# A change to a kernel

A Trainium2 kernel in Tile for eight cores. Each change is traced through the code before it is run; then its result is given, and at the end why.

## The inputs

From the reference program:

~~~python
kernel_name = 'mk_prb_d1_jaxref_r8_ab3586'
~~~

The reference program's inputs, by name, type and shape, before any split over the cores:

~~~text
L0_attn_input_seq_embs: bfloat16 [1, 2048, 256]
L0_attn_Wq: bfloat16 [256, 256]
L0_attn_Wk: bfloat16 [256, 256]
L0_attn_Wv: bfloat16 [256, 256]
L0_ffn_w_ln1: bfloat16 [256]
L0_ffn_wq: bfloat16 [256, 256]
L0_ffn_bq: bfloat16 [256]
L0_ffn_wk: bfloat16 [256, 256]
L0_ffn_bk: bfloat16 [256]
L0_ffn_wv: bfloat16 [256, 256]
L0_ffn_bv: bfloat16 [256]
L0_ffn_wo: bfloat16 [256, 256]
L0_ffn_w_ln2: bfloat16 [256]
L0_ffn_w_router: bfloat16 [256, 8]
L0_ffn_w_gate_e: bfloat16 [8, 256, 176]
L0_ffn_w_up_e: bfloat16 [8, 256, 176]
L0_ffn_w_down_e: bfloat16 [8, 176, 256]
L0_ffn_w_sh_gate: bfloat16 [256, 704]
L0_ffn_w_sh_up: bfloat16 [256, 704]
L0_ffn_w_sh_down: bfloat16 [704, 256]
L0_ffn_w_sh_eg: bfloat16 [256, 1]
~~~

## The kernel

This version passes the check below. Lines that stand in the diff are not repeated here, as marked.

~~~python
# ... lines 1 to 8 stand in the diff
I32 = mybir.dt.int32
A = mybir.AluOpType
# ... lines 11 to 39 stand in the diff
            if h < 15 - dp:
                mA[dp, h] = -30000.0
    cm = np.where(np.arange(128)[None, :] <= np.arange(128)[:, None], 0.0, -30000.0)
# ... lines 43 to 55 stand in the diff
    out = outs[0]
    I = {k.replace("L0_ffn_", "").replace("L0_attn_", "a_"): v[tuple([slice(None)] * len(v.shape))] for k, v in ins.items()}
# ... lines 58 to 111 stand in the diff
        sel9 = t_([9, 17 * 128], FH, "sel9")
        SP.dma_start(out=sel9[:], in_=C["sel9"][:, :])
        wg = t_([128, 2, 2112], BF, "wg")
        wu = t_([128, 2, 2112], BF, "wu")
        for w, ne, nsh in ((wg, "w_gate_e", "w_sh_gate"), (wu, "w_up_e", "w_sh_up")):
            for kt in range(2):
                SP.dma_start(out=w[:, kt, 0:1408].rearrange("p (e i) -> p e i", e=8),
                             in_=I[ne][:, 128 * kt:128 * kt + 128, :].rearrange("e p i -> p e i"))
            SP.dma_start(out=w[:, :, 1408:2112], in_=I[nsh].rearrange("(t p) i -> p t i", p=128))
        wd = t_([128, 17, 256], BF, "wd")
# ... lines 122 to 230 stand in the diff
            pmt = psm()
# ... lines 232 to 361 stand in the diff
            V.tensor_scalar(ss[:], ss[:], 1.0 / 256, 1e-6, A.mult, A.add)
            r2 = wk.tile([128, 1], F32, name="r2")
# ... lines 364 to 379 stand in the diff
            V.tensor_scalar(nl1[:], t8[:, 0:1], -1.0, None, A.mult)
# ... lines 381 to 423 stand in the diff
~~~

## The check

Each version is built for the chip and then run in the instruction-level simulator with its race detector on. The run must end, and the outputs must be finite and agree with the reference within bounds. A version can fail by a data race, a semaphore race, a deadlock, NaN or inf, wrong values, a read of memory that it has not written, or a refusal by the build. The simulator fills memory that was never written with NaN and refuses most reads of bytes that still belong to an earlier tile. Tile gives a tile its slot at its first write; tiles of one tag take their slots in the order in which the code first writes them, while other ready work may be reordered; a deadlock over slots is found when the kernel is built.

## Change 1, to the kernel above

~~~diff
--- before.py
+++ after.py
@@ -1,8 +1,9 @@
+import contextlib
 import numpy as np
 import ml_dtypes
 import concourse.bass as bass
+from concourse.kernels.custom_comms.mesh import tile_mesh_allgather_device
 from concourse import mybir
-from concourse.kernels.custom_comms.mesh import tile_mesh_allgather_device
 F32 = mybir.dt.float32
 BF = mybir.dt.bfloat16
 FH = mybir.dt.float16
@@ -11,29 +12,16 @@
 ACT = mybir.ActivationFunctionType
 AX = mybir.AxisListType
 RG = [list(range(8))]
-SHIFT = 30.0
+SHIFT = 73.0
 def input_shard_spec():
-    c8 = ("core_a", "core_b", "hbm")
-    return {
-        "L0_ffn_wq": (None, c8), "L0_ffn_wk": (None, c8), "L0_ffn_wv": (None, c8),
-        "L0_ffn_bq": (c8,), "L0_ffn_bk": (c8,), "L0_ffn_bv": (c8,),
-    }
+    return {}
 def _consts():
-    bf = ml_dtypes.bfloat16
     inv = 1.0 / 1000000.0 ** (np.arange(0, 16, 2, dtype=np.float64) / 16)
-    ang = np.arange(2048, dtype=np.float64)[None, :] * inv[:, None]
-    ang = np.concatenate([ang, ang], 0)
+    ang = np.arange(2048, dtype=np.float64)[:, None] * inv[None, :]
+    ang = np.concatenate([ang, ang], 1)
     cos, sin = np.cos(ang), np.sin(ang)
-    sgn = np.where(np.arange(16) < 8, -1.0, 1.0)[:, None]
-    grp = np.concatenate([cos, sin * sgn], 0)
-    tab = np.concatenate([grp * 0.25, grp * 0.25, grp, grp], 0)
-    selq = np.zeros((128, 128)); selk = np.zeros((128, 128))
-    for g in range(4):
-        h = g % 2
-        for d in range(16):
-            for cs in range(2):
-                selq[h * 32 + cs * 16 + d, 32 * g + 1 + d] = 1
-                selk[64 + h * 32 + cs * 16 + d, 32 * g + 1 + d] = 1
+    sgn = np.where(np.arange(16) < 8, -1.0, 1.0)[None, :]
+    rt = np.concatenate([cos * 0.25, sin * sgn * 0.25, cos, sin * sgn], 1)
     mA = np.zeros((16, 16))
     for dp in range(16):
         for h in range(16):
@@ -43,13 +31,10 @@
     sel9 = np.zeros((9, 17 * 128))
     for c in range(2112):
         sel9[min(c // 176, 8), c] = 1
-    onek = np.zeros((128, 1)); onek[::32] = 1
     return dict(
-        tab=tab.astype(np.float16),
-        ch=np.concatenate([np.eye(128), selq, selk, cm], 1).astype(np.float16),
-        cb=np.concatenate([np.eye(128), np.tile(mA.reshape(1, 256), (128, 1))], 1).astype(bf),
+        rt=rt.astype(np.float16),
+        ch=np.concatenate([np.eye(128), cm, np.tile(mA.reshape(1, 256), (128, 1))], 1).astype(np.float16),
         sel9=sel9.astype(np.float16),
-        onek=onek.astype(np.float32),
     )
 def kernel(tc, ins, outs):
     nc = tc.nc
@@ -58,54 +43,46 @@
     x = I["a_input_seq_embs"]
     C = {k: nc.inline_tensor(v, name="cst_" + k) for k, v in _consts().items()}
     V, S, G, T, SP = nc.vector, nc.scalar, nc.gpsimd, nc.tensor, nc.sync
-    import contextlib
     with contextlib.ExitStack() as st:
         sb = st.enter_context(tc.sbuf_pool(name="sb", bufs=1))
         wk = st.enter_context(tc.sbuf_pool(name="wk", bufs=2))
-        pp = st.enter_context(tc.sbuf_pool(name="pp", bufs=4))
-        ps_s = st.enter_context(tc.psum_pool(name="ps_s", bufs=2))
+        pp = st.enter_context(tc.sbuf_pool(name="pp", bufs=6))
+        ps_s = st.enter_context(tc.psum_pool(name="ps_s", bufs=3))
         ps_a = st.enter_context(tc.psum_pool(name="ps_a", bufs=1))
-        ps_m = st.enter_context(tc.psum_pool(name="ps_m", bufs=3))
+        ps_m = st.enter_context(tc.psum_pool(name="ps_m", bufs=1))
         def t_(shape, dt, name, pool=sb, **k):
             return pool.tile(shape, dt, name=name, **k)
         def psm(dt=F32, n=512):
             return ps_m.tile([128, n], dt, name="m", tag="m")
+        def pss(dt=F32, n=512):
+            return ps_s.tile([128, 2, n], dt, name="s", tag="s")
+        avb = ps_a.tile([128, 512], F32, name="avb")
+        av = avb[:, 0:256]
         pid = SP.partition_id()
-        xall = t_([128, 16, 256], BF, "xall")
-        xv = x[0].rearrange("(j p) c -> p j c", p=128)
-        SP.dma_start(out=xall[:, 0:4, :], in_=xv[:, 0:4, :])
+        xo = t_([128, 2, 256], BF, "xo")
+        rt = t_([128, 2, 64], FH, "rt")
+        xv = x[0].rearrange("(t n) c -> n t c", t=2)
+        SP.dma_start(out=xo[:], in_=xv[bass.ds(pid * 128, 128)])
+        rv = C["rt"][:, :].rearrange("(t n) c -> n t c", t=2)
+        SP.dma_start(out=rt[:], in_=rv[bass.ds(pid * 128, 128)])
         ch = t_([128, 512], FH, "ch")
         S.dma_start(out=ch[:], in_=C["ch"][:, :])
-        identh, selq, selk, cmask = (ch[:, 128 * i:128 * i + 128] for i in range(4))
-        wst = t_([128, 2, 3, 32], BF, "wst")
+        identh, cmask, maskA = ch[:, 0:128], ch[:, 128:256], ch[:, 256:512]
+        wst = t_([128, 2, 768], BF, "wst")
         for i, n in enumerate(["wq", "wk", "wv"]):
-            S.dma_start(out=wst[:, :, i, :], in_=I[n].rearrange("(t p) c -> p t c", p=128))
+            S.dma_start(out=wst[:, :, 256 * i:256 * i + 256], in_=I[n].rearrange("(t p) c -> p t c", p=128))
         wln1 = t_([128, 2], BF, "wln1")
         S.dma_start(out=wln1[:], in_=I["w_ln1"].rearrange("(t p) -> p t", p=128))
-        wln2 = t_([128, 2], BF, "wln2")
-        brow = t_([1, 96], BF, "brow")
+        bia = t_([128, 768], BF, "bia")
         for i, n in enumerate(["bq", "bk", "bv"]):
-            S.dma_start(out=brow[:, 32 * i:32 * i + 32], in_=I[n].unsqueeze(0))
-        onek = t_([128, 1], F32, "onek")
-        S.dma_start(out=onek[:], in_=C["onek"][:, :])
-        tab = t_([128, 2048], FH, "tab")
-        SP.dma_start(out=tab[:, 0:512], in_=C["tab"][:, 0:512])
-        for c in range(1, 4):
-            SP.dma_start(out=xall[:, 4 * c:4 * c + 4, :], in_=xv[:, 4 * c:4 * c + 4, :])
-        SP.dma_start(out=tab[:, 512:2048], in_=C["tab"][:, 512:2048])
-        xo = t_([128, 2, 256], BF, "xo")
-        for c in range(4):
-            SP.dma_start(out=xo[(c % 2) * 64:(c % 2) * 64 + 64, c // 2, :],
-                         in_=x[0, bass.ds(pid * 64 + 512 * c, 64), :])
-        cb = t_([128, 384], BF, "cb")
-        SP.dma_start(out=cb[:], in_=C["cb"][:, :])
-        identb, maskA = cb[:, 0:128], cb[:, 128:384]
+            SP.dma_start(out=bia[:, 256 * i:256 * i + 256], in_=I[n].unsqueeze(0).to_broadcast([128, 256]))
         wA = t_([128, 3, 2, 256], BF, "wA")
         for i, n in enumerate(["a_Wq", "a_Wk", "a_Wv"]):
             SP.dma_start(out=wA[:, i, :, :], in_=I[n].rearrange("(t p) c -> p t c", p=128))
+        wo = t_([128, 2, 256], BF, "wo")
+        SP.dma_start(out=wo[:], in_=I["wo"].rearrange("(s p) c -> p s c", p=128))
+        wln2 = t_([128, 2], BF, "wln2")
         SP.dma_start(out=wln2[:], in_=I["w_ln2"].rearrange("(t p) -> p t", p=128))
-        wo = t_([32, 8, 256], BF, "wo")
-        SP.dma_start(out=wo[:], in_=I["wo"].rearrange("(s p) c -> p s c", p=32))
         wr = t_([128, 2, 9], BF, "wr")
         SP.dma_start(out=wr[:, :, 0:8], in_=I["w_router"].rearrange("(t p) e -> p t e", p=128))
         SP.dma_start(out=wr[:, :, 8:9], in_=I["w_sh_eg"].rearrange("(t p) e -> p t e", p=128))
@@ -122,109 +99,121 @@
         SP.dma_start(out=wd[:, 0:11, :], in_=I["w_down_e"].rearrange("e i h -> (e i) h").rearrange("(t p) h -> p t h", p=128))
         SP.dma_start(out=wd[:, 11:16, :], in_=I["w_sh_down"][0:640, :].rearrange("(t p) h -> p t h", p=128))
         SP.dma_start(out=wd[0:64, 16, :], in_=I["w_sh_down"][640:704, :])
-        vext = t_([128, 16, 2, 64], BF, "vext")
-        G.memset(vext[:], 1.0)
+        qa = [t_([128, 1024], FH, f"qa{t}") for t in range(2)]
+        ka = [t_([128, 1024], FH, f"ka{t}") for t in range(2)]
+        qf = [t_([128, 1024], FH, f"qf{t}") for t in range(2)]
+        vext = [t_([128, 8, 64], BF, f"vext{t}") for t in range(2)]
+        vsend = [t_([128, 8, 2, 32], BF, f"vsend{t}") for t in range(2)]
+        for t in range(2):
+            G.memset(qa[t][:], 0.0)
+            G.memset(ka[t][:], 0.0)
+            for g in range(4):
+                G.memset(ka[t][32 * g:32 * g + 1, :], 1.0)
+            G.memset(vsend[t][:, :, :, 16:32], 0.0)
+            G.memset(vsend[t][:, :, :, 16:17], 1.0)
         mt = t_([128, 16, 4, 32], FH, "mt")
         G.memset(mt[:], 0.0)
-        kpad = t_([128, 2, 272], BF, "kpad")
-        vpad = t_([128, 2, 272], BF, "vpad")
+        kpad = t_([128, 2, 272], FH, "kpad")
+        vpad = t_([128, 2, 272], FH, "vpad")
         G.memset(kpad[:], 0.0)
         G.memset(vpad[:], 0.0)
-        ones1 = t_([1, 128], BF, "ones1")
-        G.memset(ones1[:], 1.0)
-        w1 = t_([128, 2, 128], FH, "w1")
-        wv = t_([128, 2, 32], FH, "wv")
-        w1f = t_([128, 2], F32, "w1f")
-        V.tensor_copy(w1f[:], wln1[:])
-        for kt in range(2):
-            d = w1[:, kt, :].rearrange("p (q s e) -> p q s e", q=4, s=2)
-            s_ = wst[:, kt, 0:2, :].rearrange("p a b -> p (a b)").rearrange("p (q e) -> p q e", q=4)
-            sc = w1f[:, kt:kt + 1]
-            G.tensor_scalar(d[:, :, 0, :], s_, sc, None, A.mult)
-            G.tensor_scalar(d[:, :, 1, 0:8], s_[:, :, 8:16], sc, None, A.mult)
-            G.tensor_scalar(d[:, :, 1, 8:16], s_[:, :, 0:8], sc, None, A.mult)
-            G.tensor_scalar(wv[:, kt, :], wst[:, kt, 2, :], sc, None, A.mult)
-        b1 = t_([1, 128], BF, "b1")
-        bd = b1[:].rearrange("o (q s e) -> o q s e", q=4, s=2)
-        bs = brow[:, 0:64].rearrange("o (q e) -> o q e", q=4)
-        G.tensor_copy(bd[:, :, 0, :], bs)
-        G.tensor_copy(bd[:, :, 1, 0:8], bs[:, :, 8:16])
-        G.tensor_copy(bd[:, :, 1, 8:16], bs[:, :, 0:8])
-        bps = psm()
-        T.matmul(bps[:, 0:1], lhsT=b1[:], rhs=ones1[:, 0:1], start=True, stop=True)
-        T.matmul(bps[:, 32:64], lhsT=ones1[:], rhs=brow[:, 64:96], start=True, stop=True)
-        bqk = t_([128, 1], F32, "bqk")
-        bv = t_([128, 32], F32, "bv")
-        V.tensor_copy(bqk[:], bps[:, 0:1])
-        V.tensor_copy(bv[:], bps[:, 32:64])
         def rsqrt(y, v, shape, pool):
             i = pool.tile(shape, I32, name="rsi", tag="rsi")
             V.tensor_scalar(i[:], v.bitcast(I32), 1, None, A.logical_shift_right)
             V.tensor_scalar(y.bitcast(I32), i[:], -1.0, 1597463007.0, A.mult, A.add)
             a = pool.tile(shape, F32, name="rsa", tag="rsa")
-            for _ in range(3):
+            for _ in range(2):
                 V.tensor_tensor(out=a[:], in0=v, in1=y, op=A.mult)
                 V.scalar_tensor_tensor(out=a[:], in0=a[:], scalar=-0.5, in1=y, op0=A.mult, op1=A.mult)
                 V.scalar_tensor_tensor(out=y, in0=a[:], scalar=1.5, in1=y, op0=A.add, op1=A.mult)
-        def stats(src, n, pre):
-            s6 = wk.tile([128, n, 6], F32, name="s6" + pre)
-            mv = wk.tile([128, n, 2], F32, name="mv" + pre)
-            for j in range(n):
-                V.bn_stats(s6[:, j, :], src[:, j, :])
-                V.bn_aggr(mv[:, j, :], s6[:, j, :])
-            return mv
-        hT = t_([128, 2, 2048], FH, "hT")
-        qa = t_([128, 2048], FH, "qa")
-        qf = t_([128, 2048], FH, "qf")
-        ka = t_([128, 2048], FH, "ka")
-        def qkv(c):
-            sl = slice(512 * c, 512 * c + 512)
-            mv = stats(xall[:, 4 * c:4 * c + 4, :], 4, "")
-            vs = wk.tile([128, 4], F32, name="vs")
-            V.tensor_scalar(vs[:], mv[:, :, 1], 1.0 + 1e-6, 1e-11, A.mult, A.add)
-            r = wk.tile([128, 4], F32, name="r")
-            rsqrt(r[:], vs[:], [128, 4], wk)
-            h16 = wk.tile([128, 4, 256], FH, name="h16")
-            for j in range(4):
-                e = V if c == 0 else G
-                e.tensor_scalar(h16[:, j, :], xall[:, 4 * c + j, :], mv[:, j, 0:1], r[:, j:j + 1], A.subtract, A.mult)
-            pt = psm(FH, 1024)
-            ptv = pt[:].rearrange("p (k t) -> p k t", k=2)
-            for j in range(4):
-                for kt in range(2):
-                    T.transpose(ptv[:, kt, 128 * j:128 * j + 128], h16[:, j, 128 * kt:128 * kt + 128], identh)
-            V.tensor_copy(hT[:, :, sl], ptv)
-            pq = psm()
-            for kt in range(2):
-                T.matmul(pq[:], lhsT=w1[:, kt, :], rhs=hT[:, kt, sl], start=kt == 0, stop=kt == 1)
-            pv = psm()
-            for j in range(4):
-                for kt in range(2):
-                    T.matmul(pv[:, 32 * j:32 * j + 32], lhsT=hT[:, kt, 512 * c + 128 * j:512 * c + 128 * j + 128],
-                             rhs=wv[:, kt, :], start=kt == 0, stop=kt == 1)
-            u = wk.tile([128, 512], FH, name="u")
-            V.scalar_tensor_tensor(out=u[:], in0=pq[:], scalar=bqk[:], in1=tab[:, sl], op0=A.add, op1=A.mult)
-            pk = psm()
-            T.matmul(pk[:], lhsT=selk, rhs=u[:], start=True, stop=True)
-            V.tensor_scalar(ka[:, sl], pk[:], onek[:], None, A.add)
-            pqa = psm()
-            T.matmul(pqa[:], lhsT=selq, rhs=u[:], start=True, stop=True)
-            V.tensor_copy(qa[:, sl], pqa[:])
-            for dup in range(2):
-                V.tensor_tensor(out=vext[:, 4 * c:4 * c + 4, :, 16 * dup:16 * dup + 16],
-                                in0=pv[:, 0:128].rearrange("p (j h e) -> p j h e", j=4, h=2),
-                                in1=bv[:].rearrange("p (h e) -> p h e", h=2).unsqueeze(1).to_broadcast([128, 4, 2, 16]), op=A.add)
-            mx = ps_s.tile([128, 2, 512], F32, name="s", tag="s")
-            for j in range(4):
-                for h in range(2):
-                    first = c == 0 and j == 0
-                    if first:
-                        T.matmul(mx[:, h, 0:128], lhsT=identh, rhs=cmask, start=True, stop=False)
-                    T.matmul(mx[:, h, 128 * j:128 * j + 128],
-                             lhsT=qa[32 * h:32 * h + 32, 512 * c + 128 * j:512 * c + 128 * j + 128],
-                             rhs=ka[32 * h:32 * h + 32, 0:128], start=not first, stop=True, tile_position=(32 * h, 0))
+        s6 = t_([128, 2, 6], F32, "s6")
+        mv = t_([128, 2, 2], F32, "mv")
+        xc = t_([128, 2, 256], FH, "xc")
+        for t in range(2):
+            V.bn_stats(s6[:, t, :], xo[:, t, :])
+            V.bn_aggr(mv[:, t, :], s6[:, t, :])
+            V.tensor_scalar(xc[:, t, :], xo[:, t, :], mv[:, t, 0:1], None, A.subtract)
+        vs = t_([128, 2, 2], F32, "vs")
+        V.tensor_scalar(vs[:, 0, :], mv[:, :, 1], 1.0 + 1e-6, 1e-11, A.mult, A.add)
+        V.tensor_scalar(vs[:, 1, :], mv[:, :, 1], 1e-5, None, A.add)
+        sd = t_([128, 2, 2], F32, "sd")
+        S.activation(sd[:], vs[:], ACT.Sqrt)
+        rr = t_([128, 2, 2], F32, "rr")
+        V.reciprocal(rr[:], sd[:])
+        w1f = t_([128, 2], F32, "w1f")
+        G.tensor_copy(w1f[:], wln1[:])
+        w2f = t_([128, 2], F32, "w2f")
+        G.tensor_copy(w2f[:], wln2[:])
+        hT = t_([128, 2, 2, 128], FH, "hT")
+        for t in range(2):
+            pt = pss(FH, 1024)
+            for kt in range(2):
+                T.transpose(pt[:, kt, 0:128], xc[:, t, 128 * kt:128 * kt + 128], identh)
+            V.tensor_scalar(hT[:, t, 0, :], pt[:, 0, 0:128], w1f[:, 0:1], None, A.mult)
+            S.activation(hT[:, t, 1, :], pt[:, 1, 0:128], ACT.Copy, scale=w1f[:, 1:2])
+            pj = pss()
+            for kt in range(2):
+                T.matmul(pj[:, 0, :], lhsT=hT[:, t, kt, :], rhs=wst[:, kt, 0:512], start=kt == 0, stop=kt == 1)
+            for kt in range(2):
+                T.matmul(pj[:, 1, 0:256], lhsT=hT[:, t, kt, :], rhs=wst[:, kt, 512:768], start=kt == 0, stop=kt == 1)
+            qk = wk.tile([128, 2, 16, 16], FH, name="qk")
+            V.scalar_tensor_tensor(out=qk[:].rearrange("p x h d -> p (x h d)"), in0=pj[:, 0, :], scalar=rr[:, 0, t:t + 1],
+                                   in1=bia[:, 0:512], op0=A.mult, op1=A.add)
+            rtv = rt[:, t, :].rearrange("p (x s e) -> p x s e", x=2, s=2)
+            t1 = wk.tile([128, 2, 16, 16], FH, name="t1")
+            t2 = wk.tile([128, 2, 16, 16], FH, name="t2")
+            V.tensor_tensor(out=t1[:], in0=qk[:], in1=rtv[:, :, 0, :].unsqueeze(2).to_broadcast([128, 2, 16, 16]), op=A.mult)
+            for hf in range(2):
+                V.tensor_tensor(out=t2[:, :, :, 8 * hf:8 * hf + 8], in0=qk[:, :, :, 8 - 8 * hf:16 - 8 * hf],
+                                in1=rtv[:, :, 1, 8 * hf:8 * hf + 8].unsqueeze(2).to_broadcast([128, 2, 16, 8]), op=A.mult)
+            qkp = wk.tile([128, 2, 2, 8, 16], FH, name="qkp")
+            for x_ in range(2):
+                V.tensor_tensor(out=qkp[:, x_].rearrange("p e s d -> p s e d"),
+                                in0=t1[:, x_].rearrange("p (s e) d -> p s e d", e=2),
+                                in1=t2[:, x_].rearrange("p (s e) d -> p s e d", e=2), op=A.add)
+            pq = psm(FH, 1024)
+            for i in range(4):
+                T.transpose(pq[:, 128 * i:128 * i + 128], qkp[:, i // 2, i % 2].rearrange("p s d -> p (s d)"), identh)
+            qkT = t_([128, 4, 128], FH, f"qkT{t}")
+            S.activation(qkT[:].rearrange("p i n -> p (i n)"), pq[:, 0:512], ACT.Copy)
+            V.scalar_tensor_tensor(out=vsend[t][:, :, :, 0:16], in0=pj[:, 1, 0:256].rearrange("p (s h d) -> p s h d", s=8, h=2),
+                                   scalar=rr[:, 0, t:t + 1],
+                                   in1=bia[:, 512:768].rearrange("p (s h d) -> p s h d", s=8, h=2), op0=A.mult, op1=A.add)
+            with tc.collective(replica_groups=RG, shared_outs=[qa[t][:], ka[t][:], vext[t][:]], sems=2) as cc:
+                s1, s2 = cc.sems
+                n = 0
+                for i in range(4):
+                    dst = (qa, ka)[i // 2][t]
+                    for dup in range(2):
+                        g = 32 * (i % 2 + 2 * dup) + 1
+                        n += cc.remote_dma_broadcast_einops(dst[g:g + 16, :].rearrange("d (r n) -> d r n", r=8), qkT[:, i, :],
+                                                            remote_sem=s1, rearrange="R (S d) n -> S d R n")
+                n2 = cc.remote_dma_broadcast_einops(vext[t][:], vsend[t][:].rearrange("p s h f -> p s (h f)"),
+                                                    remote_sem=s2, rearrange="R p S f -> S p R f")
+                cc.wait_inc(s1, n, acquire=[qa[t][:], ka[t][:]])
+                cc.wait_inc(s2, n2, acquire=[vext[t][:]])
+        def prep(c):
+            t, lc = c // 2, 512 * (c % 2)
             m8 = wk.tile([128, 2, 4], F32, name="m8")
-            V.tensor_reduce(m8[:], mx[:].rearrange("p h (j k) -> p h j k", j=4), axis=AX.X, op=A.max, negate=True)
+            if c == 0:
+                for j in range(4):
+                    mx = pss()
+                    for h in range(2):
+                        q_ = qa[0][32 * h:32 * h + 32, 128 * j:128 * j + 128]
+                        T.matmul(mx[:, h, 128 * j:128 * j + 128], lhsT=identh, rhs=cmask, start=True, stop=False)
+                        T.matmul(mx[:, h, 128 * j:128 * j + 128], lhsT=q_, rhs=ka[0][32 * h:32 * h + 32, 128 * j:128 * j + 128],
+                                 start=False, stop=True, tile_position=(32 * h, 0))
+                        if j:
+                            T.matmul(mx[:, h, 0:128 * j], lhsT=q_, rhs=ka[0][32 * h:32 * h + 32, 0:128 * j],
+                                     start=True, stop=True, tile_position=(32 * h, 0))
+                    V.tensor_reduce(m8[:, :, j], mx[:, :, 0:128 * j + 128], axis=AX.X, op=A.max, negate=True)
+            else:
+                mx = pss()
+                for j in range(4):
+                    for h in range(2):
+                        T.matmul(mx[:, h, 128 * j:128 * j + 128], lhsT=qa[t][32 * h:32 * h + 32, lc + 128 * j:lc + 128 * j + 128],
+                                 rhs=ka[0][32 * h:32 * h + 32, 0:128], start=True, stop=True, tile_position=(32 * h, 0))
+                V.tensor_reduce(m8[:], mx[:].rearrange("p h (j k) -> p h j k", j=4), axis=AX.X, op=A.max, negate=True)
             for dup in range(2):
                 V.tensor_scalar(mt[:, 4 * c:4 * c + 4, 2 * dup:2 * dup + 2, 0].rearrange("p j h -> p h j"),
                                 m8[:], -SHIFT, None, A.add)
@@ -232,130 +221,153 @@
             for j in range(4):
                 T.matmul(pmt[:, 128 * j:128 * j + 128], lhsT=mt[:, 4 * c + j, :, :].rearrange("p g e -> p (g e)"),
                          rhs=identh, start=True, stop=True)
-            V.tensor_tensor(out=qf[:, sl], in0=pmt[:], in1=qa[:, sl], op=A.add)
-        ctx = t_([128, 4, 512], FH, "ctx")
-        def attn(c):
-            av = ps_a.tile([128, 512], F32, name="av", tag="av")
-            nkb = 4 * c + 4
-            for kb in range(nkb):
-                w0 = max(0, kb - 4 * c) * 128
-                s = ps_s.tile([128, 2, 512], F32, name="s", tag="s")
+            V.tensor_tensor(out=qf[t][:, lc:lc + 512], in0=pmt[:], in1=qa[t][:, lc:lc + 512], op=A.add)
+        csend = [t_([128, 8, 2, 32], F32, f"csend{t}") for t in range(2)]
+        crecv = [t_([128, 16, 32], F32, f"crecv{t}") for t in range(2)]
+        ptiles = {}
+        def scores(c, kb):
+            t, lc = c // 2, 512 * (c % 2)
+            w0 = max(0, kb - 4 * c) * 128
+            s = pss()
+            for h in range(2):
+                g = 32 * (h + 2 * (kb % 2))
+                T.matmul(s[:, h, w0:512], lhsT=ka[kb // 8][g:g + 32, 128 * (kb % 8):128 * (kb % 8) + 128],
+                         rhs=qf[t][g:g + 32, lc + w0:lc + 512], start=True, stop=True, tile_position=(g, 0))
+            return s
+        def expo(c, kb, s):
+            w0 = max(0, kb - 4 * c) * 128
+            p = pp.tile([128, 2, 512], BF, name="p")
+            S.activation(p[:, :, w0:512], s[:, :, w0:512], ACT.Exp)
+            if kb >= 4 * c:
+                G.affine_select(out=p[:, :, w0:w0 + 128], in_=p[:, :, w0:w0 + 128], pattern=[[0, 2], [1, 128]],
+                                compare_op=A.is_ge, fill=0.0, base=0, channel_multiplier=-1)
+            ptiles[c, kb] = p
+        def avm(c, kb):
+            b0 = max(0, kb - 4 * c)
+            p = ptiles.pop((c, kb))
+            for h in range(2):
+                for j in range(4):
+                    T.matmul(av[32 * j:32 * j + 32, 128 * h + 32 * b0:128 * h + 128].rearrange("p (b i) -> p b i", i=32),
+                             lhsT=vext[kb // 8][:, kb % 8, 32 * h:32 * h + 32],
+                             rhs=p[:, h, :].rearrange("k (b j i) -> k j b i", j=4, i=32)[:, j, b0:, :],
+                             start=kb == 0 and h == 0, stop=kb == 4 * c + 3 and h == 1, tile_position=(0, 32 * j))
+            if kb == 4 * c + 3:
                 for h in range(2):
-                    T.matmul(s[:, h, w0:512], lhsT=ka[32 * h:32 * h + 32, 128 * kb:128 * kb + 128],
-                             rhs=qf[32 * h:32 * h + 32, 512 * c + w0:512 * c + 512], start=True, stop=True,
-                             tile_position=(32 * h, 0))
-                p = pp.tile([128, 2, 512], BF, name="p")
-                S.activation(p[:, :, w0:512], s[:, :, w0:512], ACT.Exp)
-                if kb >= 4 * c:
-                    G.affine_select(out=p[:, :, w0:w0 + 128], in_=p[:, :, w0:w0 + 128], pattern=[[0, 2], [1, 128]],
-                                    compare_op=A.is_ge, fill=0.0, base=0, channel_multiplier=-1)
-                for h in range(2):
-                    T.matmul(av[64 * h:64 * h + 64, w0:512], lhsT=vext[:, kb, h, :], rhs=p[:, h, w0:512],
-                             start=kb == 0, stop=kb == nkb - 1, tile_position=(0, 64 * h))
-            rl = wk.tile([128, 512], F32, name="rl")
-            for h in range(2):
-                V.reciprocal(rl[64 * h:64 * h + 32, :], av[64 * h + 32:64 * h + 64, :])
-                V.tensor_tensor(out=ctx[64 * h:64 * h + 32, c, :], in0=av[64 * h:64 * h + 32, :],
-                                in1=rl[64 * h:64 * h + 32, :], op=A.mult)
-        qkv(0)
-        attn(0)
-        qkv(1)
-        attn(1)
-        qkv(2)
-        attn(2)
-        qkv(3)
-        attn(3)
-        mvo = stats(xo, 2, "o")
-        vo = sb.tile([128, 2], F32, name="vo")
-        V.tensor_scalar(vo[:], mvo[:, :, 1], 1e-5, None, A.add)
-        ro = sb.tile([128, 2], F32, name="ro")
-        rsqrt(ro[:], vo[:], [128, 2], sb)
+                    V.transpose(csend[c // 2][:, 4 * (c % 2):4 * (c % 2) + 4, h, :],
+                                av[:, 128 * h:128 * h + 128].rearrange("p (b e) -> p b e", e=32))
+                if c % 2 == 1:
+                    t = c // 2
+                    with tc.collective(replica_groups=RG, shared_outs=[crecv[t][:]], sems=1) as cc:
+                        (rs,) = cc.sems
+                        n = cc.remote_dma_broadcast_einops(crecv[t][:].rearrange("p (r h) f -> p r (h f)", h=2),
+                                                           csend[t][:].rearrange("p s h f -> p s (h f)"),
+                                                           remote_sem=rs, rearrange="R p S f -> S p R f")
+                        cc.wait_inc(rs, n, acquire=[crecv[t][:]])
         xn = t_([128, 2, 256], F32, "xn")
-        xnb = t_([128, 2, 256], BF, "xnb")
-        for t in range(2):
-            V.tensor_scalar(xn[:, t, :], xo[:, t, :], mvo[:, t, 0:1], ro[:, t:t + 1], A.subtract, A.mult)
-            V.tensor_copy(xnb[:, t, :], xn[:, t, :])
-        xnT = t_([128, 2, 256], BF, "xnT")
-        px = psm(BF, 1024)
-        pxv = px[:, 0:512].rearrange("p (k t) -> p k t", k=2)
-        for t in range(2):
-            for kt in range(2):
-                T.transpose(pxv[:, kt, 128 * t:128 * t + 128], xnb[:, t, 128 * kt:128 * kt + 128], identb)
-        V.tensor_copy(xnT[:], pxv)
+        xnb = t_([128, 2, 256], FH, "xnb")
+        xnT = t_([128, 2, 2, 128], FH, "xnT")
         waT = t_([128, 2, 3, 256], BF, "waT")
-        for i in range(3):
-            pw = psm(BF, 1024)
-            pwv = pw[:, 0:512].rearrange("p (k o) -> p k o", k=2)
-            for it in range(2):
-                for ot in range(2):
-                    T.transpose(pwv[:, it, 128 * ot:128 * ot + 128], wA[:, i, ot, 128 * it:128 * it + 128], identb)
-            for it in range(2):
-                V.tensor_copy(waT[:, it, i, :].rearrange("p (d h) -> p h d", d=16),
-                              pwv[:, it, :].rearrange("p (h d) -> p h d", h=16))
         base = t_([128, 2, 256], F32, "base")
-        def win(tl, t, outer, inner):
+        bx = t_([128, 2, 256], F32, "bx")
+        identb = t_([128, 128], BF, "identb")
+        G.tensor_copy(identb[:], identh)
+        def prepA():
+            for t in range(2):
+                V.tensor_scalar(xn[:, t, :], xo[:, t, :], mv[:, t, 0:1], rr[:, 1, t:t + 1], A.subtract, A.mult)
+                G.tensor_copy(xnb[:, t, :], xn[:, t, :])
+                yield
+            for i in range(3):
+                pw = psm(BF, 1024)
+                pwv = pw[:, 0:512].rearrange("p (k o) -> p k o", k=2)
+                for it in range(2):
+                    for ot in range(2):
+                        T.transpose(pwv[:, it, 128 * ot:128 * ot + 128], wA[:, i, ot, 128 * it:128 * it + 128], identb)
+                V.tensor_copy(waT[:, :, i, :].rearrange("p k (d h) -> p k h d", d=16),
+                              pwv.rearrange("p k (h d) -> p k h d", h=16))
+                yield
+            px = psm(FH, 1024)
+            pxv = px[:, 0:512].rearrange("p (t k n) -> p t k n", t=2, k=2)
+            for t in range(2):
+                for kt in range(2):
+                    T.transpose(pxv[:, t, kt, :], xnb[:, t, 128 * kt:128 * kt + 128], identh)
+            V.tensor_copy(xnT[:], pxv)
+            yield
+        def win(tl, t, outer, inner, d0, nd):
             b = tl[:, t, :]
-            return bass.AP(b.tensor, b.offset + 1, [b.ap[0], (outer, 16), (inner, 16), (1, 16)])
-        for t in range(2):
-            pa = ps_s.tile([128, 2, 512], F32, name="s", tag="s")
-            for it in range(2):
-                T.matmul(pa[:, 0, :], lhsT=xnT[:, it, 128 * t:128 * t + 128], rhs=waT[:, it, 0:2, :].rearrange("p a b -> p (a b)"),
-                         start=it == 0, stop=it == 1)
-                T.matmul(pa[:, 1, 0:256], lhsT=xnT[:, it, 128 * t:128 * t + 128], rhs=waT[:, it, 2, :],
-                         start=it == 0, stop=it == 1)
-            qA = wk.tile([128, 256], BF, name="qA")
-            V.tensor_copy(qA[:], pa[:, 0, 0:256])
-            V.tensor_copy(kpad[:, t, 16:272], pa[:, 0, 256:512])
-            V.tensor_copy(vpad[:, t, 16:272], pa[:, 1, 0:256])
-            prod = t_([128, 16, 16, 16], BF, "prod", wk)
-            V.tensor_tensor(out=prod[:], in0=qA[:].rearrange("p (d h) -> p d h", d=16).unsqueeze(2).to_broadcast([128, 16, 16, 16]),
-                            in1=win(kpad, t, 16, 1), op=A.mult)
-            pS = psm()
-            T.matmul(pS[:, 0:256], lhsT=identb, rhs=maskA, start=True, stop=False)
-            for d in range(16):
-                T.matmul(pS[:, 0:256], lhsT=identb, rhs=prod[:, d, :, :].rearrange("p a b -> p (a b)"), start=False, stop=d == 15)
+            return bass.AP(b.tensor, b.offset + 1 + d0 * outer, [b.ap[0], (outer, nd), (inner, 16), (1, 16)])
+        def branchA(t, eng):
+            qA = wk.tile([128, 256], FH, name="qA")
+            for i in range(3):
+                if i == 0:
+                    pa = psm()
+                if i == 2:
+                    pa = psm()
+                o = pa[:, 256 * (i % 2):256 * (i % 2) + 256]
+                for it in range(2):
+                    T.matmul(o, lhsT=xnT[:, t, it, :], rhs=waT[:, it, i, :], start=it == 0, stop=it == 1)
+                V.tensor_copy((qA[:], kpad[:, t, 16:272], vpad[:, t, 16:272])[i], o)
+                yield
+            prod = t_([128, 16, 16, 16], FH, "prod", wk)
+            hp = t_([128, 8, 16, 16], FH, "hp", wk)
+            def products(mk):
+                for d0 in range(0, 16, 4):
+                    eng.tensor_tensor(out=prod[:, d0:d0 + 4], in0=mk(d0)[0], in1=mk(d0)[1], op=A.mult)
+                    if d0 >= 8:
+                        V.tensor_tensor(out=hp[:, d0 - 8:d0 - 4], in0=prod[:, d0 - 8:d0 - 4], in1=prod[:, d0:d0 + 4], op=A.add)
+                    yield
+            qv = qA[:].rearrange("p (d h) -> p d h", d=16)
+            yield from products(lambda d0: (qv[:, d0:d0 + 4].unsqueeze(2).to_broadcast([128, 4, 16, 16]),
+                                            win(kpad, t, 16, 1, d0, 4)))
+            m2 = psm()[:, 0:256]
+            T.matmul(m2, lhsT=identh, rhs=maskA, start=True, stop=False)
+            for d in range(8):
+                T.matmul(m2, lhsT=identh, rhs=hp[:, d, :, :].rearrange("p a b -> p (a b)"), start=False, stop=d == 7)
+            yield
             mA = wk.tile([128, 16], F32, name="mA")
-            pSv = pS[:, 0:256].rearrange("p (e h) -> p e h", e=16)
+            pSv = m2.rearrange("p (e h) -> p e h", e=16)
             V.tensor_reduce(mA[:], pSv.rearrange("p e h -> p h e"), axis=AX.X, op=A.max)
             dA = wk.tile([128, 16, 16], F32, name="dA")
             V.tensor_tensor(out=dA[:], in0=pSv, in1=mA[:].unsqueeze(1).to_broadcast([128, 16, 16]), op=A.subtract)
-            pA = wk.tile([128, 16, 16], BF, name="pA")
+            pA = wk.tile([128, 16, 16], FH, name="pA")
             S.activation(pA[:], dA[:], ACT.Exp)
+            yield
             lA = wk.tile([128, 16], F32, name="lA")
             V.tensor_reduce(lA[:], pA[:].rearrange("p e h -> p h e"), axis=AX.X, op=A.add)
             rA = wk.tile([128, 16], F32, name="rA")
             V.reciprocal(rA[:], lA[:])
-            tmp = t_([128, 16, 16, 16], BF, "prod", wk, tag="prod")
-            V.tensor_tensor(out=tmp[:], in0=pA[:].unsqueeze(2).to_broadcast([128, 16, 16, 16]), in1=win(vpad, t, 1, 16), op=A.mult)
-            pO = psm()
-            for d in range(16):
-                T.matmul(pO[:, 0:256], lhsT=identb, rhs=tmp[:, d, :, :].rearrange("p a b -> p (a b)"), start=d == 0, stop=d == 15)
+            prod = t_([128, 16, 16, 16], FH, "prod", wk, tag="prod")
+            hp = t_([128, 8, 16, 16], FH, "hp", wk, tag="hp")
+            yield from products(lambda d0: (pA[:, d0:d0 + 4].unsqueeze(2).to_broadcast([128, 4, 16, 16]),
+                                            win(vpad, t, 1, 16, d0, 4)))
+            m2 = psm()[:, 0:256]
+            for d in range(8):
+                T.matmul(m2, lhsT=identh, rhs=hp[:, d, :, :].rearrange("p a b -> p (a b)"), start=d == 0, stop=d == 7)
+            yield
             oA = wk.tile([128, 256], F32, name="oA")
-            V.tensor_tensor(out=oA[:].rearrange("p (h d) -> p h d", h=16), in0=pO[:, 0:256].rearrange("p (d h) -> p h d", d=16),
+            V.tensor_tensor(out=oA[:].rearrange("p (h d) -> p h d", h=16), in0=m2.rearrange("p (d h) -> p h d", d=16),
                             in1=rA[:].unsqueeze(2).to_broadcast([128, 16, 16]), op=A.mult)
-            V.tensor_tensor(out=base[:, t, :], in0=oA[:], in1=xo[:, t, :], op=A.add)
-        crecv = t_([32, 8, 256], FH, "crecv")
-        with tc.collective(replica_groups=RG, shared_outs=[crecv[:]], sems=1) as cc:
-            (recv,) = cc.sems
-            n = 0
-            for c in range(4):
-                for h in range(2):
-                    n += cc.remote_dma_broadcast_einops(
-                        crecv[16 * h:16 * h + 16, :, 64 * c:64 * c + 64],
-                        ctx[64 * h:64 * h + 16, c, :].rearrange("p (s f) -> p s f", s=8),
-                        remote_sem=recv, rearrange="R p S f -> S p R f")
-            cc.wait_inc(recv, n, acquire=[crecv[:]])
-        h2T = t_([128, 2, 256], FH, "h2T")
-        combT = t_([9, 256], FH, "combT")
-        w2f = t_([128, 2], F32, "w2f")
-        V.tensor_copy(w2f[:], wln2[:])
-        for t in range(2):
+            G.tensor_tensor(out=bx[:, t, :], in0=oA[:], in1=xo[:, t, :], op=A.add)
+            yield
+        oall = [t_([128, 8, 256], BF, f"oall{t}") for t in range(2)]
+        def tail(t, last):
+            rl = wk.tile([128, 16], F32, name="rl")
+            V.reciprocal(rl[:], crecv[t][:, :, 16])
+            cn = wk.tile([128, 256], FH, name="cn")
+            V.tensor_tensor(out=cn[:].rearrange("p (h d) -> p h d", h=16), in0=crecv[t][:, :, 0:16],
+                            in1=rl[:].unsqueeze(2).to_broadcast([128, 16, 16]), op=A.mult)
+            yield
+            pt = psm(FH, 1024)
+            for kt in range(2):
+                T.transpose(pt[:, 128 * kt:128 * kt + 128], cn[:, 128 * kt:128 * kt + 128], identh)
+            cT = wk.tile([128, 2, 128], FH, name="cT")
+            V.tensor_copy(cT[:].rearrange("p k n -> p (k n)"), pt[:, 0:256])
+            yield
             po = psm()
-            for s_ in range(8):
-                T.matmul(po[:, 0:256], lhsT=crecv[:, s_, 128 * t:128 * t + 128], rhs=wo[:, s_, :], start=s_ == 0, stop=s_ == 7)
+            for kt in range(2):
+                T.matmul(po[:, 0:256], lhsT=cT[:, kt, :], rhs=wo[:, kt, :], start=kt == 0, stop=kt == 1)
             x2 = wk.tile([128, 256], F32, name="x2")
             V.tensor_tensor(out=x2[:], in0=po[:, 0:256], in1=xn[:, t, :], op=A.add)
-            V.tensor_tensor(out=base[:, t, :], in0=base[:, t, :], in1=x2[:], op=A.add)
+            yield
             sq = wk.tile([128, 256], F32, name="sq")
             ss = wk.tile([128, 1], F32, name="ss")
             S.activation(sq[:], x2[:], ACT.Square, accum_out=ss[:])
@@ -364,16 +376,20 @@
             rsqrt(r2[:], ss[:], [128, 1], wk)
             h2 = wk.tile([128, 256], FH, name="h2")
             V.tensor_scalar(h2[:], x2[:], r2[:], None, A.mult)
+            yield
             ph = psm(FH, 1024)
             for kt in range(2):
                 T.transpose(ph[:, 128 * kt:128 * kt + 128], h2[:, 128 * kt:128 * kt + 128], identh)
-            for kt in range(2):
-                V.tensor_scalar(h2T[:, kt, 128 * t:128 * t + 128], ph[:, 128 * kt:128 * kt + 128], w2f[:, kt:kt + 1], None, A.mult)
+            h2T = wk.tile([128, 2, 128], FH, name="h2T")
+            for kt in range(2):
+                V.tensor_scalar(h2T[:, kt, :], ph[:, 128 * kt:128 * kt + 128], w2f[:, kt:kt + 1], None, A.mult)
+            yield
             pl = psm()
             for kt in range(2):
-                T.matmul(pl[:, 0:9], lhsT=h2T[:, kt, 128 * t:128 * t + 128], rhs=wr[:, kt, :], start=kt == 0, stop=kt == 1)
+                T.matmul(pl[:, 0:9], lhsT=h2T[:, kt, :], rhs=wr[:, kt, :], start=kt == 0, stop=kt == 1)
             lg = wk.tile([128, 9], F32, name="lg")
             V.tensor_copy(lg[:], pl[:, 0:9])
+            yield
             t8 = wk.tile([128, 8], F32, name="t8")
             V.max(t8[:], lg[:, 0:8])
             nl1 = wk.tile([128, 1], F32, name="nl1")
@@ -381,43 +397,97 @@
             ee = wk.tile([128, 8], F32, name="ee")
             es = wk.tile([128, 1], F32, name="es")
             S.activation(ee[:], lg[:, 0:8], ACT.Exp, bias=nl1[:], accum_out=es[:])
+            th = wk.tile([128, 1], F32, name="th")
+            S.activation(th[:], lg[:, 8:9], ACT.Tanh, scale=0.5)
             V.reciprocal(es[:], es[:])
             cm9 = wk.tile([128, 9], F32, name="cm9")
             V.scalar_tensor_tensor(out=cm9[:, 0:8], in0=lg[:, 0:8], scalar=t8[:, 1:2], in1=ee[:], op0=A.is_ge, op1=A.mult)
-            th = wk.tile([128, 1], F32, name="th")
-            S.activation(th[:], lg[:, 8:9], ACT.Tanh, scale=0.5)
             cmh = wk.tile([128, 9], FH, name="cmh")
-            V.tensor_scalar(cmh[:, 0:8], cm9[:, 0:8], es[:], None, A.mult)
-            V.tensor_scalar(cmh[:, 8:9], th[:], 0.5, 0.5, A.mult, A.add)
+            f = 0.5
+            V.tensor_scalar(cmh[:, 0:8], cm9[:, 0:8], es[:], f, A.mult, A.mult)
+            V.tensor_scalar(cmh[:, 8:9], th[:], 0.5 * f, 0.5 * f, A.mult, A.add)
+            yield
             pc = psm(FH, 1024)
             T.transpose(pc[0:9, 0:128], cmh[:], identh)
-            V.tensor_copy(combT[:, 128 * t:128 * t + 128], pc[0:9, 0:128])
-        act = t_([128, 17, 256], BF, "act")
-        for it in range(17):
-            m = 128 if it < 16 else 64
-            gu = ps_s.tile([128, 2, 512], F32, name="s", tag="s")
-            for kt in range(2):
-                T.matmul(gu[0:m, 0, 0:256], lhsT=wg[:, kt, 128 * it:128 * it + m], rhs=h2T[:, kt, :], start=kt == 0, stop=kt == 1)
-            for kt in range(2):
-                T.matmul(gu[0:m, 0, 256:512], lhsT=wu[:, kt, 128 * it:128 * it + m], rhs=h2T[:, kt, :], start=kt == 0, stop=kt == 1)
-            T.matmul(gu[0:m, 1, 0:256], lhsT=sel9[:, 128 * it:128 * it + m], rhs=combT[:], start=True, stop=True)
-            sg = wk.tile([128, 256], BF, name="sg")
-            S.activation(sg[0:m, :], gu[0:m, 0, 0:256], ACT.Silu)
-            cbs = wk.tile([128, 256], BF, name="cbs")
-            S.activation(cbs[0:m, :], gu[0:m, 1, 0:256], ACT.Copy)
-            tu = wk.tile([128, 256], BF, name="tu")
-            V.tensor_tensor(out=tu[0:m, :], in0=gu[0:m, 0, 256:512], in1=sg[0:m, :], op=A.mult)
-            V.tensor_tensor(out=act[0:m, it, :], in0=tu[0:m, :], in1=cbs[0:m, :], op=A.mult)
-        og = t_([128, 2, 256], BF, "og")
-        for t in range(2):
-            py = psm()
+            combT = wk.tile([9, 128], FH, name="combT")
+            V.tensor_copy(combT[:], pc[0:9, 0:128])
+            yield
+            cbs = wk.tile([128, 17, 128], BF, name="cbs")
+            act = wk.tile([128, 17, 128], BF, name="act")
+            for i0 in range(0, 17, 4):
+                n = min(4, 17 - i0)
+                m = 128 if i0 < 16 else 64
+                pb = psm()
+                for i in range(n):
+                    T.matmul(pb[0:m, 128 * i:128 * i + 128], lhsT=sel9[:, 128 * (i0 + i):128 * (i0 + i) + m], rhs=combT[:],
+                             start=True, stop=True)
+                S.activation(cbs[0:m, i0:i0 + n, :].rearrange("p i n -> p (i n)"), pb[0:m, 0:128 * n], ACT.Copy)
+                yield
+            step = 4 if last else 2
+            for i0 in range(0, 17, step):
+                n = min(step, 17 - i0)
+                m = 128 if i0 < 16 else 64
+                if last:
+                    gu = pss()
+                    pg, pu = gu[:, 0, :], gu[:, 1, :]
+                else:
+                    gu = psm()
+                    pg, pu = gu[:, 0:256], gu[:, 256:512]
+                for p_, w in ((pg, wg), (pu, wu)):
+                    for i in range(n):
+                        for kt in range(2):
+                            T.matmul(p_[0:m, 128 * i:128 * i + 128], lhsT=w[:, kt, 128 * (i0 + i):128 * (i0 + i) + m],
+                                     rhs=h2T[:, kt, :], start=kt == 0, stop=kt == 1)
+                nn = 128 * n
+                th2 = wk.tile([128, 512], BF, name="th2")
+                S.activation(th2[0:m, 0:nn], pg[0:m, 0:nn], ACT.Tanh, scale=0.5)
+                tu = wk.tile([128, 512], BF, name="tu")
+                V.scalar_tensor_tensor(out=tu[0:m, 0:nn], in0=th2[0:m, 0:nn], scalar=1.0, in1=pg[0:m, 0:nn], op0=A.add, op1=A.mult)
+                tv = wk.tile([128, 512], BF, name="tv")
+                V.tensor_tensor(out=tv[0:m, 0:nn], in0=tu[0:m, 0:nn], in1=pu[0:m, 0:nn], op=A.mult)
+                V.tensor_tensor(out=act[0:m, i0:i0 + n, :].rearrange("p i n -> p (i n)"), in0=tv[0:m, 0:nn],
+                                in1=cbs[0:m, i0:i0 + n, :].rearrange("p i n -> p (i n)"), op=A.mult)
+                yield
+            m2 = psm()[:, 0:256]
             for it in range(17):
                 m = 128 if it < 16 else 64
-                T.matmul(py[:, 0:256], lhsT=act[0:m, it, 128 * t:128 * t + 128], rhs=wd[0:m, it, :], start=it == 0, stop=it == 16)
-            V.tensor_tensor(out=og[:, t, :], in0=py[:, 0:256], in1=base[:, t, :], op=A.add)
-        oall = t_([128, 8, 2, 256], BF, "oall")
-        tile_mesh_allgather_device(tc, oall[:].rearrange("p r t f -> p r (t f)"), og[:].rearrange("p t f -> p (t f)"),
-                                   "R p f -> S p R f", replica_groups=RG)
-        ov = out[0].rearrange("(c r i) f -> c i r f", c=4, r=8)
-        for c in range(4):
-            SP.dma_start(out=ov[c], in_=oall[(c % 2) * 64:(c % 2) * 64 + 64, :, c // 2, :])
+                T.matmul(m2, lhsT=act[0:m, it, :], rhs=wd[0:m, it, :], start=it == 0, stop=it == 16)
+            G.tensor_tensor(out=base[:, t, :], in0=bx[:, t, :], in1=x2[:], op=A.add)
+            og = wk.tile([128, 256], BF, name="og")
+            V.tensor_tensor(out=og[:], in0=m2, in1=base[:, t, :], op=A.add)
+            yield
+            tile_mesh_allgather_device(tc, oall[t][:], og[:], "R p f -> S p R f", replica_groups=RG, stream="out")
+            SP.dma_start(out=out[0, 1024 * t:1024 * t + 1024, :].rearrange("(r p) f -> p r f", p=128), in_=oall[t][:])
+            yield
+        units = [(c, kb) for c in range(4) for kb in range(4 * c + 4)]
+        import itertools
+        fill1 = itertools.chain(prepA(), branchA(0, G), branchA(1, G))
+        fill2 = tail(0, False)
+        def pump(g, n):
+            for _ in range(n):
+                if next(g, 0) == 0:
+                    break
+        prep(0)
+        prev = []
+        for u in range(0, len(units), 2):
+            pair = units[u:u + 2]
+            c, kb = pair[0]
+            ss = [scores(*k) for k in pair]
+            for k, s in zip(pair, ss):
+                expo(*k, s)
+            for k in prev:
+                avm(*k)
+            prev = pair
+            if kb == max(0, 4 * c - 2) and c < 3:
+                prep(c + 1)
+            if c < 2:
+                pump(fill1, 3)
+            else:
+                pump(fill1, 1)
+                pump(fill2, 2)
+        for k in prev:
+            avm(*k)
+        pump(fill1, 100)
+        pump(fill2, 100)
+        for _ in tail(1, True):
+            pass
~~~

### Trace

**Step 1, hunks in order.**
- Imports move. `SHIFT` goes from 30 to 73. `input_shard_spec` becomes empty, so weights are whole on each core.
- `_consts`: `rt` [2048,64] replaces `tab`, and `ch` now holds identity, `cm` and `mA`.
- Pools: `pp` 6, `ps_s` 3, `ps_m` 1, and one lasting `avb`.
- Loads: each core takes 128 tokens of each half, and `wst`, `bia` and `wo` change shape.
- New `qa`, `ka`, `qf`, `vext`, `vsend` per half; QKV is local, then sent by collectives on `s1`, `s2`.
- `prep`, `scores`, `expo`, `avm` replace `attn`; context goes through `csend` and `crecv`.
- `prepA`, `branchA`, `tail` become generators, interleaved by `pump`; the output gather is per half.

**Step 2, PSUM space.** `pss` is [128,2,512] F32, or [128,2,1024] FH: 4096 bytes, two banks. Three slots take 6 banks, `avb` 1, `m` 1. The sum is 8 of 8. It fits.

**Step 3, token maps.** `"(t n) c -> n t c"` at `pid * 128` gives core R tokens 1024t+128R. Block kb is then half kb//8, core kb%8. `scores` reads `ka[kb // 8]` at column 128*(kb%8), and `avm` reads `vext[kb // 8][:, kb % 8, ...]`. At kb=0, 9, 15 these are (0,0), (1,1), (1,7). The maps agree.

**Step 4, is the rotation right?** `rt` holds cos·¼, sin·¼, cos, sin, matching `(x s e)`. For hf=0, `t2[0:8]` takes `qk[8:16]` and negative sine; for hf=1, `t2[8:16]` takes `qk[0:8]` and positive sine. The norm scale `rr` is applied after the projection and before the bias, and the mean is removed in `xc`; this equals the old order. The rotation holds.

**Step 5, the exchange.** `qkp` is [p,x,e,s,d] with head 2s+e. The transpose for i puts `(s d)` on 128 partitions. `"R (S d) n -> S d R n"` delivers to core S its 16 rows, written at 32*(i%2+2*dup)+1. For i=3, dup=1 that is rows 97 to 112 of `ka`.

Row 32g of `ka` is 1.0 by `G.memset`; other rows are zero. Could a peer's write land before the memset? The tiles are named in `shared_outs`, and the ready signals of a collective are what peers wait for. Later reads stand behind `cc.wait_inc(..., acquire=...)`. `n` sums eight broadcasts on `s1`; `n2` counts one on `s2`. The helper's internals are not printed.

**Step 6, `vext` is never memset; who fills it?** `vsend` has columns 0:16 from V, 16 one, 17:32 zero, for both heads. The broadcast writes `vext[p, R, 0:64]` for all R. Every byte is covered.

**Step 7, `prep(0)`.** For j=0 the mask matmul starts bank h, and the score adds with `start=False`. For j=3 the same happens at columns 384:512, then a start matmul fills 0:384. That last start clears bits, not data, and the group at 384 is finished. The reduce reads 0:512, all written. For c≥1 four start matmuls fill 512 columns. Each head has its own bank, so the score matmuls of row tiles 0 and 32 never share one.

**Step 8, `avb` accumulation.** Start is set only at kb=0, h=0, once for each j. The PSUM page of the Trainium skill says a start clears the whole bank on the written quadrants. For quadrant j, h=0 writes columns 0:128; h=1 at 128:256 has no start, finds clear bits and overwrites. At kb=1 both add. At c=1, kb=5, b0=1 and columns 128h+32 onward add. For the next c, kb=0 clears again, after `V.transpose` has read `av`, a dependency Tile draws on the same tile. Column tiles 0/32/64/96 use disjoint partitions of the bank, which the page allows. Sound.

**Step 9, transpose back.** Element (32j+f, 32b+i) goes to partition 32j+i, block b. Partition 32j+i is the token inside block b, so `csend[n, 4(c%2)+b, h, f]` is right. `crecv[p, 2R+h, f]` then has the sum at f=16, which `tail` inverts.

**Step 10, does SHIFT 73 break the range?** The exponent is score minus an estimated max minus 73. The estimate comes from keys the row does see, so the sum is at least about e^-73, 2e-32, normal in fp32 and BF. Its reciprocal is about 5e31. Overflow needs a later key about 160 above the estimate. The shift rounds in FH, but equally for all keys of a row, so it cancels.

**Step 11, `ps_m` has one slot and `pa` lives across a yield. Can it deadlock?** Yields: `prepA` 6, `branchA` 15 each. c=0 pumps 2·3, ending `prepA`; c=1 pumps 12 of A0. `prep(2)` comes after A0's third step, when both `pa` tiles are done.

In c=2, pairs 1 to 3 finish A0. Pair 4 runs A1's i=0, then tail steps 7 and 8, and step 8 first-writes `pc`. Only pair 5 writes `pa[:, 256:512]`.

So `pc` needs a slot released by a matmul coded after it. That matmul reads only `xnT` and `waT` and, in the same bank, follows the copy of `pa[:, 0:256]` to `qA`; its own copy goes to `kpad`; none of these depends on `pc`. It is ready work that may be moved ahead, and the first-write order pa, pc, pb, second pa stays intact. No cycle is formed.

**Step 12, trace order of the fills.** The c=1 pair kb=6,7 is consumed by `avm` in the first pair of c=2, before `pump(fill2, 2)`, so `crecv[0]` is filled before `tail(0)` reads it. Tail needs 24 steps and gets 12+16. `bx[0]` is written at A0's last step, pair 3 of c=2; tail reads it at step 23, in c=3. `tail(1)` runs after everything.

**Step 13, `branchA` arithmetic.** `win` reaches 1+240+15+15=271 of 272. `hp[0:4]` is prod[0:4]+prod[8:12], `hp[4:8]` the other two; eight matmuls sum sixteen. G touches only SBUF. `products` closes over `prod` and `hp`, rebound before its second use.

**Step 14, expert part.** `tu` is (1+tanh(g/2))·g, twice silu; `f = 0.5` halves both kinds of weight. For it=16, m=64 throughout, and the last matmul reads `act[0:64]`. Each V operation takes at most one PSUM operand. Two Newton steps leave about 5e-6.

**Step 15, operands of unknown form.** `identb` is passed to `T.transpose` as a tile without `[:]`, and `stream="out"` is a new argument. Neither acceptance is printed, and the Trainium skill does not say.

**Step 16, weighing.** No certain fault follows from the printed lines. The riskiest new access is `pa`'s second half across the one-slot pool; the independence of its matmul from `pc` closes it. Remaining doubt lies in the builder's acceptance of step 15 and in the collective helper. The forecast is a pass.

Verdict before the run: it passes the check (chance of passing: 73 in 100).

### Result

The version passed the check.

## Why change 1 passed

A near version read memory that it had not written, or went out of bounds:

~~~text
concourse.bass_interp.WorkerFailure: Worker process crashed during simulation: 1 (exit code 1), 4 (exit code 1), 5 (exit code 1), 6 (exit code 1), 7 (exit code 1), 8 (exit code 1)
Worker 1 raised RuntimeError: Attempt to read data for sbuf tensor bx_301 (id: 61) accessed memory that's uninitialized
(The other workers' errors are in this exception's `raised`, and on stderr.)
~~~

From that version to this one:

~~~diff
--- before.py
+++ after.py
@@ -372,5 +372,4 @@
             ss = wk.tile([128, 1], F32, name="ss")
             S.activation(sq[:], x2[:], ACT.Square, accum_out=ss[:])
-            G.tensor_tensor(out=base[:, t, :], in0=bx[:, t, :], in1=x2[:], op=A.add)
             V.tensor_scalar(ss[:], ss[:], 1.0 / 256, 1e-6, A.mult, A.add)
             r2 = wk.tile([128, 1], F32, name="r2")
@@ -454,4 +453,5 @@
                 m = 128 if it < 16 else 64
                 T.matmul(m2, lhsT=act[0:m, it, :], rhs=wd[0:m, it, :], start=it == 0, stop=it == 16)
+            G.tensor_tensor(out=base[:, t, :], in0=bx[:, t, :], in1=x2[:], op=A.add)
             og = wk.tile([128, 256], BF, name="og")
             V.tensor_tensor(out=og[:], in0=m2, in1=base[:, t, :], op=A.add)
~~~

The near version broke at `bx[0]`, written by one generator and read by another in an order set only by `pump`. Tile derives a dependency from the order in which the code writes the accesses, so a read traced before its write gets no wait.

For c=0 and c=1 the six pairs pump `fill1` 18 times: 6 steps of `prepA` and 12 of `branchA(0, G)`. Its step 15, which writes `bx[:, t, :]`, comes in pair 3 of c=2.

The near version read `bx` beside `S.activation(sq[:], x2[:], ACT.Square, accum_out=ss[:])`. That is step 4 of `tail(0, False)`, reached in pair 2 of c=2, before the write. The message names it: "sbuf tensor bx_301" with memory "that's uninitialized".

Here `G.tensor_tensor(out=base[:, t, :], in0=bx[:, t, :], in1=x2[:], op=A.add)` stands after the last `m2` matmuls, step 23. Two tail steps per pair make 12 in c=2, so step 23 falls in pair 6 of c=3. `pump(fill1, 100)` finishes `bx[1]` before `tail(1, True)`.

The deciding rule is program order, read from the code and confirmed by the message.

On a chip. No chip run of this version is shown, and a pass in the simulator leaves that open.

The trace in hindsight. The forecast was right. Step 12 decided it: "`bx[0]` is written at A0's last step, pair 3 of c=2; tail reads it at step 23, in c=3" recounts exactly.

Step 11 was incomplete. Besides `pa`, two more tiles of tag "m" are read after a later one is first written: `m2` of `branchA(0, G)` step 14 is read in step 15, with `po` between, and `m2` of `branchA(1, G)` step 8 in step 9, with two `gu` between. Their readers do not need those tiles.

Step 16 ranked `pa` riskiest; the near run points to `bx`. Step 15 rested on unprinted builder code, step 5's ready signals likewise. The pass settles that `identb` and `stream="out"` are accepted and that the slots build.

To carry over. When generators are interleaved by a pump, count the yields of each and check, pair by pair, that every tile one generator reads has already been written in program order by the other.
